# A change to a kernel

A Trainium2 kernel in Tile for eight cores. Each change is traced through the code before it is run; then its result is given, and at the end why.

## The inputs

From the reference program:

~~~python
kernel_name = 'mk_seq_postln_d1_jaxref_r8_0adee2'
~~~

The reference program's inputs, by name, type and shape, before any split over the cores:

~~~text
L0_attn_x: bfloat16 [4, 1024, 128]
L0_attn_Wq: bfloat16 [128, 128]
L0_attn_Wk: bfloat16 [128, 128]
L0_attn_Wv: bfloat16 [128, 128]
L0_attn_Wo: bfloat16 [128, 128]
L0_attn_Wg1: bfloat16 [128, 8]
L0_attn_Wg2: bfloat16 [8, 128]
L0_attn_ln_w: bfloat16 [128]
L0_attn_ln_b: bfloat16 [128]
L0_ffn_gate_w: bfloat16 [128, 8]
L0_ffn_Wg: bfloat16 [8, 128, 352]
L0_ffn_Wu: bfloat16 [8, 128, 352]
L0_ffn_Wd: bfloat16 [8, 352, 128]
L0_ffn_Sg: bfloat16 [128, 176]
L0_ffn_Su: bfloat16 [128, 176]
L0_ffn_Sd: bfloat16 [176, 128]
~~~

## The kernel

This version passes the check below.

~~~python
import numpy as np
import ml_dtypes
import concourse.bass as bass
import concourse.tile as tile
from concourse import mybir
from concourse.libnrt import (
    PhysicalAddress,
    get_dma_mask_from_physical,
    logical_to_physical_core_id,
)
BF = mybir.dt.bfloat16
FH = mybir.dt.float16
F32 = mybir.dt.float32
U32 = mybir.dt.uint32
ACT = mybir.ActivationFunctionType
ALU = mybir.AluOpType
EPS = 1e-5
NE = 8
NI = 352
NG = 2
TG = 256
NCH = 2
SC = 64.0
def input_shard_spec():
    return {"L0_attn_x": (("core_a", "core_b"), None, None)}
def _rope_tables():
    d = 8
    inv = 1.0 / 10000.0 ** (np.arange(0, d, 2, dtype=np.float32) / np.float32(d))
    pos = np.arange(1024, dtype=np.float32)
    ang = (pos[:, None] * inv[None, :].astype(np.float32)).astype(np.float32)
    cos = np.concatenate([np.cos(ang), np.cos(ang)], axis=-1)
    sin = np.concatenate([-np.sin(ang), np.sin(ang)], axis=-1)
    t = np.stack([cos, sin], axis=0).reshape(2, 2, 4, 128, 8) / 8.0
    own = t.transpose(1, 3, 0, 2, 4)
    pre = np.stack([np.zeros_like(own[0]), own[0]])
    t = np.stack([pre, own], axis=2).reshape(256, 128)
    return np.ascontiguousarray(t).astype(np.float16)
def _consts():
    ident = np.eye(128, dtype=np.float32)
    m = np.arange(128) % 64
    causal = (np.arange(64)[None, :] >= m[:, None]).astype(np.float32)
    p = np.arange(128)
    bd = (p[:, None] // 8 == p[None, :] // 8).astype(np.float32)
    cen = ident - 1.0 / 128
    return np.concatenate([ident, causal, bd, cen], axis=1).astype(np.float16)
def _identb():
    return np.eye(128, dtype=np.float32).astype(ml_dtypes.bfloat16)
def _consts32():
    p = np.arange(128)
    maskj = (((p[:, None] % 32) // 8) == np.arange(4)[None, :]).astype(np.float32)
    half = np.stack([(p < 64) * 0.5, (p >= 64) * 0.5], axis=1).astype(np.float32)
    iota8 = np.tile(np.arange(8, dtype=np.float32)[None, :], (128, 1))
    return np.concatenate([maskj, half, iota8], axis=1).astype(np.float32)
def kernel(tc, ins, outs):
    nc = tc.nc
    out = outs[0]
    x = ins["L0_attn_x"]
    Wq, Wk, Wv, Wo = (ins["L0_attn_" + n] for n in ("Wq", "Wk", "Wv", "Wo"))
    Wg1, Wg2 = ins["L0_attn_Wg1"], ins["L0_attn_Wg2"]
    ln_w, ln_b = ins["L0_attn_ln_w"], ins["L0_attn_ln_b"]
    gate_w = ins["L0_ffn_gate_w"]
    Wg, Wu, Wd = ins["L0_ffn_Wg"], ins["L0_ffn_Wu"], ins["L0_ffn_Wd"]
    Sg, Su, Sd = ins["L0_ffn_Sg"], ins["L0_ffn_Su"], ins["L0_ffn_Sd"]
    rope_d = nc.inline_tensor(_rope_tables(), name="rope_tab")
    const_d = nc.inline_tensor(_consts(), name="const_tab")
    identb_d = nc.inline_tensor(_identb(), name="identb_tab")
    const32_d = nc.inline_tensor(_consts32(), name="const32_tab")
    with (
        tc.sbuf_pool(name="w", bufs=1) as wp,
        tc.sbuf_pool(name="a", bufs=2) as ap,
        tc.sbuf_pool(name="h", bufs=4) as hp,
        tc.psum_pool(name="ps", bufs=7) as ps,
        tc.psum_pool(name="pd", bufs=1) as pd,
    ):
        x_all = wp.tile([128, 2, 4, 128], BF, name="x_all")
        rope = wp.tile([128, 2, 2, 4, 8], FH, name="rope")
        cst = wp.tile([128, 448], FH, name="cst")
        identb = wp.tile([128, 128], BF, name="identb")
        cst32 = wp.tile([128, 14], F32, name="cst32")
        wall = wp.tile([128, 384], BF, name="wall")
        w12 = wp.tile([128, 128], FH, name="w12")
        wo_sb = wp.tile([128, 128], BF, name="wo_sb")
        wg1_sb = wp.tile([128, 8], BF, name="wg1_sb")
        wg2_sb = wp.tile([8, 128], BF, name="wg2_sb")
        lnw_sb = wp.tile([128, 1], BF, name="lnw_sb")
        lnb_sb = wp.tile([128, 1], BF, name="lnb_sb")
        gw_sb = wp.tile([128, 8], BF, name="gw_sb")
        wg_sb = wp.tile([128, 24 * 128], BF, name="wg_sb")
        wu_sb = wp.tile([128, 24 * 128], BF, name="wu_sb")
        wd_sb = wp.tile([128, 24, 128], BF, name="wd_sb")
        recv = [wp.tile([128, 8, NCH * 128], BF, name=f"recv{g}") for g in range(NG)]
        warm = wp.tile([128, 1], F32, name="warm")
        nc.vector.memset(warm[:], 0.0)
        nc.sync.dma_start(
            out=x_all[:], in_=x[0].rearrange("(h p c) e -> p h c e", h=2, c=4)
        )
        nc.scalar.dma_start(out=identb[:], in_=identb_d[:, :])
        nc.scalar.activation(warm[:], warm[:], ACT.Silu)
        nc.gpsimd.dma_start(out=wall[:, 0:128], in_=Wq[:, :])
        nc.sync.dma_start(out=wall[:, 128:256], in_=Wk[:, :])
        ppe = nc.tensor.partition_id()
        hpe = ppe % 2
        pid = nc.sync.partition_id()
        nc.scalar.dma_start(out=wall[:, 256:384], in_=Wv[:, :])
        nc.sync.dma_start(
            out=rope[:].rearrange("p a b c e -> p (a b c e)"),
            in_=rope_d[bass.ds((pid % 2) * 128, 128), :],
        )
        nc.gpsimd.dma_start(out=cst[:], in_=const_d[:, :])
        nc.gpsimd.dma_start(out=cst32[:], in_=const32_d[:, :])
        nc.gpsimd.dma_start(out=wg1_sb[:], in_=Wg1[:, :])
        nc.gpsimd.dma_start(out=wg2_sb[:], in_=Wg2[:, :])
        nc.sync.dma_start(out=wo_sb[:], in_=Wo[:, :])
        nc.sync.dma_start(out=lnw_sb[:], in_=ln_w[:].rearrange("(p o) -> p o", o=1))
        nc.sync.dma_start(out=lnb_sb[:], in_=ln_b[:].rearrange("(p o) -> p o", o=1))
        nc.sync.dma_start(out=gw_sb[:], in_=gate_w[:, :])
        nc.vector.memset(wg_sb[:, 176:256], 0.0)
        nc.vector.memset(wu_sb[:, 176:256], 0.0)
        nc.vector.memset(wd_sb[:, 1, :], 0.0)
        nc.sync.dma_start(out=wg_sb[:, 0:176], in_=Sg[:, :])
        nc.sync.dma_start(out=wu_sb[:, 0:176], in_=Su[:, :])
        nc.sync.dma_start(out=wd_sb[:, 0, :], in_=Sd[0:128, :])
        nc.sync.dma_start(out=wd_sb[0:48, 1, :], in_=Sd[128:176, :])
        wdf = Wd[:, :, :].rearrange("e i h -> (e i) h")
        for hlf in range(2):
            es = slice(4 * hlf, 4 * hlf + 4)
            cs = slice(256 + 1408 * hlf, 256 + 1408 * hlf + 1408)
            nc.sync.dma_start(
                out=wg_sb[:, cs].rearrange("p (e i) -> p e i", e=4),
                in_=Wg[es, :, :].rearrange("e p i -> p e i"),
            )
            nc.sync.dma_start(
                out=wu_sb[:, cs].rearrange("p (e i) -> p e i", e=4),
                in_=Wu[es, :, :].rearrange("e p i -> p e i"),
            )
            nc.sync.dma_start(
                out=wd_sb[:, 2 + 11 * hlf : 13 + 11 * hlf, :],
                in_=wdf[1408 * hlf : 1408 * hlf + 1408, :].rearrange("(k p) h -> p k h", p=128),
            )
        ident = cst[:, 0:128]
        causal = cst[:, 128:192]
        bdm = cst[:, 192:320]
        cen = cst[:, 320:448]
        maskj = cst32[:, 0:4]
        half5 = cst32[:, 4:6]
        iota8 = cst32[:, 6:14]
        nhalf = wp.tile([128, 4], F32, name="nhalf")
        nc.gpsimd.memset(nhalf[:], -0.5)
        r1 = [wp.tile([128, NCH, 132], F32, name=f"r1{g}") for g in range(NG)]
        for g in range(NG):
            nc.gpsimd.memset(r1[g][:, :, 128:129], float(np.sqrt(128 * EPS)))
        lnw32 = wp.tile([128, 1], F32, name="lnw32")
        w1f = wp.tile([128, 128], F32, name="w1f")
        cen32 = wp.tile([128, 128], F32, name="cen32")
        nc.gpsimd.tensor_copy(lnw32[:], lnw_sb[:])
        nc.gpsimd.tensor_scalar(
            out=w1f[:], in0=wo_sb[:], scalar1=lnw32[:, 0:1], scalar2=None, op0=ALU.mult
        )
        nc.gpsimd.tensor_copy(cen32[:], cen)
        xflat = x_all[:].rearrange("p h c e -> p (h c e)")
        xT = wp.tile([128, 512], BF, name="xT")
        xpT = wp.tile([128, 512], BF, name="xpT")
        x_ps = ps.tile([128, 4, 128], BF, name="x_ps", tag="mm")
        for c in range(4):
            nc.tensor.transpose(x_ps[:, c, :], xflat[:, bass.ds(hpe * 512 + c * 128, 128)], identb[:])
        for g in range(NG):
            eng = nc.scalar.copy if g else nc.vector.tensor_copy
            eng(
                xT[:, g * TG : (g + 1) * TG].rearrange("e (p c) -> e p c", c=4),
                x_ps[:, :, g * 64 : (g + 1) * 64].rearrange("e c p -> e p c"),
            )
        xp_ps = ps.tile([128, 4, 128], BF, name="xp_ps", tag="mm")
        for c in range(4):
            nc.tensor.transpose(xp_ps[:, c, :], x_all[:, 0, c, :], identb[:])
        nc.vector.tensor_copy(
            xpT[:].rearrange("e (p c) -> e p c", c=4), xp_ps[:].rearrange("e c p -> e p c")
        )
        qk = [wp.tile([128, NCH, 2, 128], FH, name=f"qk{g}") for g in range(NG)]
        v2 = [wp.tile([128, NCH, 2, 128], FH, name=f"v2{g}") for g in range(NG)]
        gt = [wp.tile([128, NCH, 128], FH, name=f"gt{g}") for g in range(NG)]
        qkr = [wp.tile([128, NCH, 2, 128], FH, name=f"qkr{g}") for g in range(NG)]
        def proj(g):
            for c in range(NCH):
                pj = ps.tile([128, 384], F32, name=f"pj{g}{c}", tag="mm")
                o = (g * NCH + c) * 128
                nc.tensor.matmul(pj[:], lhsT=xT[:, o : o + 128], rhs=wall[:], start=True, stop=True)
                nc.scalar.activation(
                    qk[g][:, c].rearrange("p a e -> p (a e)"), pj[:, 0:256], ACT.Silu
                )
                pjs[g].append(pj)
                if g == 1:
                    for c2 in range(2):
                        nc.scalar.activation(
                            v2[g][:, c, c2, :], pj[:, 256:384], ACT.Copy, scale=half5[:, c2 : c2 + 1]
                        )
        pjs = [[], []]
        def v2_dve(g):
            for c in range(NCH):
                nc.vector.tensor_tensor(
                    out=v2[g][:, c],
                    in0=pjs[g][c][:, 256:384].unsqueeze(1).broadcast_to([128, 2, 128]),
                    in1=half5.unsqueeze(2).broadcast_to([128, 2, 128]),
                    op=ALU.mult,
                )
        def rope_apply(dst, src, which, cs, rep, nm):
            nch = cs.stop - cs.start
            cosb = rope[:, which, 0, cs, :].unsqueeze(2).broadcast_to([128, nch, rep, 8])
            sinv = rope[:, which, 1, cs, :]
            ta = wp.tile([128, nch, rep, 8], FH, name="ta" + nm)
            tb = wp.tile([128, nch, rep, 8], FH, name="tb" + nm)
            s3 = src.rearrange("p c (h d) -> p c h d", d=8)
            nc.vector.tensor_tensor(out=ta[:], in0=s3, in1=cosb, op=ALU.mult)
            for hh in range(2):
                nc.vector.tensor_tensor(
                    out=tb[:, :, :, 4 * hh : 4 * hh + 4],
                    in0=s3[:, :, :, 4 - 4 * hh : 8 - 4 * hh],
                    in1=sinv[:, :, 4 * hh : 4 * hh + 4].unsqueeze(2).broadcast_to([128, nch, rep, 4]),
                    op=ALU.mult,
                )
            nc.vector.tensor_tensor(
                out=dst.rearrange("p c (h d) -> p c h d", d=8), in0=ta[:], in1=tb[:], op=ALU.add
            )
        kp = wp.tile([128, 4, 128], FH, name="kp")
        vp = wp.tile([128, 4, 128], FH, name="vp")
        kpr = wp.tile([128, 4, 128], FH, name="kpr")
        def prefix_proj():
            for hf in range(2):
                pp = ps.tile([128, 2, 256], F32, name=f"pp{hf}", tag="mm")
                cs = slice(2 * hf, 2 * hf + 2)
                for c in range(2):
                    o = (2 * hf + c) * 128
                    nc.tensor.matmul(
                        pp[:, c, :], lhsT=xpT[:, o : o + 128], rhs=wall[:, 128:384], start=True, stop=True
                    )
                nc.scalar.activation(kp[:, cs, :], pp[:, :, 0:128], ACT.Silu)
                nc.scalar.activation(vp[:, cs, :], pp[:, :, 128:256], ACT.Copy, scale=0.5)
        aT = wp.tile([128, 128], F32, name="aT")
        w2 = wp.tile([128, 128], FH, name="w2")
        xb = wp.tile([128, 4, 128], F32, name="xb")
        bcol = wp.tile([128, 128], FH, name="bcol")
        def prep_w12():
            w1t_ps = ps.tile([8, 128], BF, name="w1t_ps", tag="mm")
            nc.tensor.transpose(w1t_ps[:], wg1_sb[:], identb[:])
            w1t = wp.tile([8, 128], BF, name="w1t")
            nc.scalar.copy(w1t[:], w1t_ps[:])
            w12_ps = ps.tile([128, 128], F32, name="w12_ps", tag="mm")
            nc.tensor.matmul(w12_ps[:], lhsT=w1t[:], rhs=wg2_sb[:], start=True, stop=True)
            nc.scalar.copy(w12[:], w12_ps[:])
        def gates(g):
            g_ps = ps.tile([128, NCH, 128], F32, name=f"g_ps{g}", tag="mm")
            for c in range(NCH):
                o = (g * NCH + c) * 128
                nc.tensor.matmul(
                    g_ps[:, c, :], lhsT=xT[:, o : o + 128], rhs=w12[:], start=True, stop=True
                )
            nc.scalar.activation(gt[g][:], g_ps[:], ACT.Tanh, scale=0.5)
        def prep_wo():
            aT_ps = ps.tile([128, 128], F32, name="aT_ps", tag="mm")
            nc.tensor.matmul(aT_ps[:], lhsT=w1f[:], rhs=cen32[:], start=True, stop=True)
            nc.scalar.copy(aT[:], aT_ps[:])
            b_ps = ps.tile([128, 1], F32, name="b_ps", tag="mm")
            nc.tensor.matmul(b_ps[:], lhsT=wo_sb[:], rhs=lnb_sb[:], start=True, stop=True)
            nc.scalar.copy(bcol[:], b_ps[:, 0:1].broadcast_to([128, 128]))
        def prep_wo2():
            w2_ps = ps.tile([128, 128], F32, name="w2_ps", tag="mm")
            nc.tensor.matmul(w2_ps[:], lhsT=aT[:], rhs=cen32[:], start=True, stop=True)
            nc.scalar.activation(w2[:], w2_ps[:], ACT.Copy, scale=SC)
            xb_ps = ps.tile([128, 4, 128], F32, name="xb_ps", tag="mm")
            for c in range(4):
                nc.tensor.matmul(
                    xb_ps[:, c, :], lhsT=xT[:, c * 128 : (c + 1) * 128], rhs=cen,
                    start=(c == 0), stop=False,
                )
                nc.tensor.matmul(
                    xb_ps[:, c, :], lhsT=bcol[:], rhs=cen, start=False, stop=(c == 3)
                )
            nc.scalar.copy(xb[:], xb_ps[:])
        x2T = [wp.tile([128, TG], FH, name=f"x2T{g}") for g in range(NG)]
        cw = [wp.tile([128, NCH, 8], FH, name=f"cw{g}") for g in range(NG)]
        xc = [wp.tile([128, 8, TG], FH, name=f"xc{g}") for g in range(NG)]
        def attn_a(g):
            rope_apply(
                qkr[g][:].rearrange("p c a e -> p c (a e)"),
                qk[g][:].rearrange("p c a e -> p c (a e)"),
                1,
                slice(2 * g, 2 * g + 2),
                32,
                f"o{g}",
            )
            yield
            t_ps = ps.tile([128, 2, NCH, 128], FH, name=f"t_ps{g}", tag="mm")
            qkT = ap.tile([128, 2, TG], FH, name=f"qkT{g}", tag="qkT")
            qbd = ap.tile([128, 4, TG], FH, name=f"qbd{g}", tag="qbd")
            for a in range(2):
                for c in range(NCH):
                    nc.tensor.transpose(t_ps[:, a, c, :], qkr[g][:, c, a, :], ident)
            for a in range(2):
                nc.scalar.copy(qkT[:, a, :], t_ps[:, a].rearrange("p c n -> p (c n)"))
            yield
            for j in range(4):
                nc.vector.tensor_scalar(
                    out=qbd[:, j, :], in0=qkT[:, 0, :], scalar1=maskj[:, j : j + 1], scalar2=None, op0=ALU.mult
                )
            yield
            em = ap.tile([128, 4, NCH, 4, 64], FH, name=f"em{g}", tag="em")
            def energy(r):
                rows = slice(32 * r, 32 * r + 32)
                e_ps = ps.tile([128, NCH, 4, 64], F32, name=f"e_ps{g}{r}", tag="mm")
                for c in range(NCH):
                    for c2 in range(2):
                        o = c * 128 + c2 * 64
                        nc.tensor.matmul(
                            e_ps[64 * c2 : 64 * c2 + 64, c, :, :],
                            lhsT=qkT[rows, 1, o : o + 64],
                            rhs=qbd[rows, :, o : o + 64],
                            start=True,
                            stop=True,
                        )
                cb = causal.unsqueeze(1).broadcast_to([128, 8, 64])
                src = e_ps[:].rearrange("p c j n -> p (c j) n")
                eng = nc.vector
                if r == 0 or (g == 1 and r == 1):
                    et = ap.tile([128, 8, 64], FH, name=f"et{g}{r}", tag="et")
                    nc.scalar.copy(et[:], src)
                    src = et[:]
                    if r == 0:
                        eng = nc.gpsimd
                eng.tensor_tensor(
                    out=em[:, r].rearrange("p c j n -> p (c j) n"), in0=src, in1=cb, op=ALU.mult
                )
            for r in range(4):
                energy(r)
                yield
            s_ps = ps.tile([128, 4, 32], F32, name=f"s_ps{g}", tag="mm")
            terms = [(kpr[:, c], vp[:, c], 4) for c in range(4)]
            for gg in range(g):
                terms += [(qkr[gg][:, c, 1], v2[gg][:, c, c2], 4) for c in range(NCH) for c2 in range(2)]
            terms += [(qkr[g][:, i // 2, 1], v2[g][:, i // 2, i % 2], 3 - i) for i in range(3)]
            for i, (kk, vv, n) in enumerate(terms):
                for r in range(4):
                    rows = slice(32 * r, 32 * r + 32)
                    nc.tensor.matmul(
                        s_ps[rows, 4 - n :, :],
                        lhsT=kk[:, rows],
                        rhs=vv[:, rows].unsqueeze(1).broadcast_to([128, n, 32]),
                        start=(i == 0),
                        stop=(i == len(terms) - 1),
                    )
            s_sb = ap.tile([128, 4, 32], FH, name=f"s_sb{g}", tag="s_sb")
            nc.scalar.copy(s_sb[:], s_ps[:])
            yield
            s_bd = ap.tile([128, 4, 4, 32], FH, name=f"s_bd{g}", tag="s_bd")
            nc.vector.tensor_tensor(
                out=s_bd[:],
                in0=s_sb[:].unsqueeze(2).broadcast_to([128, 4, 4, 32]),
                in1=bdm.rearrange("p (r e) -> p r e", r=4).unsqueeze(1).broadcast_to([128, 4, 4, 32]),
                op=ALU.mult,
            )
            yield
            og = ap.tile([128, NCH, 128], FH, name=f"og{g}", tag="og")
            o_ps = ps.tile([128, NCH, 128], F32, name=f"o_ps{g}", tag="mm")
            for c in range(NCH):
                for c2 in range(2):
                    o = c * 128 + c2 * 64
                    nc.tensor.matmul(
                        o_ps[64 * c2 : 64 * c2 + 64, c, :],
                        lhsT=qkT[:, 0, o : o + 64],
                        rhs=s_bd[:, 2 * c + c2].rearrange("p r e -> p (r e)"),
                        start=(c == 0),
                        stop=False,
                    )
            hs = [4 * r + j for r in ((1, 2, 3, 0) if g == 0 else (2, 3, 0, 1)) for j in range(4)]
            for h in hs:
                for c in range(NCH):
                    for c2 in range(2):
                        nc.tensor.matmul(
                            o_ps[64 * c2 : 64 * c2 + 64, c, 8 * h : 8 * h + 8],
                            lhsT=em[:, h // 4, c, h % 4, :],
                            rhs=v2[g][:, c, c2, 8 * h : 8 * h + 8],
                            start=False,
                            stop=(h == hs[-1] and c == NCH - 1),
                        )
            yield
            nc.vector.scalar_tensor_tensor(
                out=og[:], in0=gt[g][:], scalar=1.0, in1=o_ps[:], op0=ALU.add, op1=ALU.mult
            )
            ogT_ps = ps.tile([128, NCH, 128], FH, name=f"ogT_ps{g}", tag="mm")
            for c in range(NCH):
                nc.tensor.transpose(ogT_ps[:, c, :], og[:, c, :], ident)
            ogT = ap.tile([128, TG], FH, name=f"ogT{g}", tag="ogT")
            nc.scalar.copy(ogT[:], ogT_ps[:].rearrange("p c n -> p (c n)"))
            rs1 = ln_rs(lambda c: og[:, c, :], f"a{g}", SC * SC)[1]
            yield
            y_ps = ps.tile([128, NCH, 128], F32, name=f"y_ps{g}", tag="mm")
            for c in range(NCH):
                nc.tensor.matmul(
                    y_ps[:, c, :], lhsT=ogT[:, c * 128 : (c + 1) * 128], rhs=w2[:], start=True, stop=True
                )
            yield
            ss = ap.tile([128, NCH], F32, name=f"ss{g}", tag="ss")
            sq = ap.tile([128, NCH, 132], BF, name=f"sq{g}", tag="sq")
            rs2 = ap.tile([128, NCH], F32, name=f"rs2{g}", tag="rs2")
            for c in range(NCH):
                nc.vector.scalar_tensor_tensor(
                    out=r1[g][:, c, 0:128],
                    in0=y_ps[:, c, :],
                    scalar=rs1[:, c : c + 1],
                    in1=xb[:, g * NCH + c, :],
                    op0=ALU.mult,
                    op1=ALU.add,
                )
                nc.scalar.activation(
                    sq[:, c, 0:129], r1[g][:, c, 0:129], ACT.Square,
                    scale=float(1.0 / np.sqrt(128.0)), accum_out=ss[:, c : c + 1],
                )
            nc.gpsimd.tensor_tensor(out=rs2[:], in0=ss[:], in1=nhalf[:, 0:NCH], op=ALU.pow)
            yield
            x2 = ap.tile([128, NCH, 128], FH, name=f"x2{g}", tag="x2")
            x2T_ps = ps.tile([128, NCH, 128], FH, name=f"x2T_ps{g}", tag="mm")
            for c in range(NCH):
                nc.scalar.activation(x2[:, c, :], r1[g][:, c, 0:128], ACT.Copy, scale=rs2[:, c : c + 1])
                nc.tensor.transpose(x2T_ps[:, c, :], x2[:, c, :], ident)
            nc.scalar.copy(
                x2T[g][:].rearrange("f (ch p) -> f ch p", ch=2),
                x2T_ps[:].rearrange("f c (n ch) -> f ch (c n)", ch=2),
            )
            l_ps = ps.tile([128, NCH, 8], F32, name=f"l_ps{g}", tag="mm")
            for c in range(NCH):
                nc.tensor.matmul(
                    l_ps[:, c, :], lhsT=x2T[g][:, c * 128 : (c + 1) * 128], rhs=gw_sb[:], start=True, stop=True
                )
            attn_state[g] = l_ps
        attn_state = {}
        def attn_b(g, xoff):
            l_ps = attn_state[g]
            lg = ap.tile([128, NCH, 8], F32, name=f"lg{g}", tag="lg")
            nc.vector.tensor_copy(lg[:], l_ps[:])
            mx = ap.tile([128, NCH, 8], F32, name=f"mx{g}", tag="mx")
            ix = ap.tile([128, NCH, 8], U32, name=f"ix{g}", tag="ix")
            for c in range(NCH):
                nc.vector.max(out=mx[:, c, :], in_=lg[:, c, :])
            dl = ap.tile([128, NCH], F32, name=f"dl{g}", tag="dl")
            nc.gpsimd.tensor_tensor(out=dl[:], in0=mx[:, :, 0], in1=mx[:, :, 1], op=ALU.subtract)
            th = ap.tile([128, NCH], F32, name=f"th{g}", tag="th")
            nc.scalar.activation(th[:], dl[:], ACT.Tanh, scale=0.5)
            pr = ap.tile([128, NCH, 2], F32, name=f"pr{g}", tag="pr")
            nc.gpsimd.tensor_scalar(out=pr[:, :, 0], in0=th[:], scalar1=0.5, scalar2=0.5, op0=ALU.mult, op1=ALU.add)
            nc.gpsimd.tensor_scalar(out=pr[:, :, 1], in0=th[:], scalar1=-0.5, scalar2=0.5, op0=ALU.mult, op1=ALU.add)
            for c in range(NCH):
                nc.vector.max_index(out=ix[:, c, :], in_max=mx[:, c, :], in_values=lg[:, c, :])
            ixf = ap.tile([128, NCH, 2], F32, name=f"ixf{g}", tag="ixf")
            nc.vector.tensor_copy(ixf[:], ix[:, :, 0:2])
            eq = ap.tile([128, NCH, 2, 8], F32, name=f"eq{g}", tag="eq")
            nc.vector.tensor_tensor(
                out=eq[:],
                in0=ixf[:].unsqueeze(3).broadcast_to([128, NCH, 2, 8]),
                in1=iota8.unsqueeze(1).unsqueeze(1).broadcast_to([128, NCH, 2, 8]),
                op=ALU.is_equal,
            )
            nc.vector.tensor_tensor(
                out=eq[:], in0=eq[:], in1=pr[:].unsqueeze(3).broadcast_to([128, NCH, 2, 8]), op=ALU.mult
            )
            nc.vector.tensor_tensor(out=cw[g][:], in0=eq[:, :, 0, :], in1=eq[:, :, 1, :], op=ALU.add)
            yield
            for ep in range(4):
                cb_ps = ps.tile([128, 2, TG], F32, name=f"cb{g}{ep}", tag="mm")
                for k in range(2):
                    for c in range(NCH):
                        nc.tensor.matmul(
                            cb_ps[:, k, c * 128 : (c + 1) * 128],
                            lhsT=cw[g][:, c, 2 * ep + k : 2 * ep + k + 1].broadcast_to([128, 128]),
                            rhs=ident,
                            start=True,
                            stop=True,
                        )
                src, eng = cb_ps[:], nc.vector
                if ep in xoff:
                    cbs = ap.tile([128, 2, TG], FH, name=f"cbs{g}{ep}", tag="cbs")
                    nc.scalar.copy(cbs[:], cb_ps[:])
                    src, eng = cbs[:], nc.gpsimd
                eng.tensor_tensor(
                    out=xc[g][:, 2 * ep : 2 * ep + 2, :],
                    in0=src,
                    in1=x2T[g][:].unsqueeze(1).broadcast_to([128, 2, TG]),
                    op=ALU.mult,
                )
                yield
        def ln_rs(src, nm, vscale):
            st = ap.tile([128, NCH, 6], F32, name="st" + nm, tag="st")
            mv = ap.tile([128, NCH, 2], F32, name="mv" + nm, tag="mv")
            rs = ap.tile([128, NCH], F32, name="rs" + nm, tag="rs")
            for c in range(NCH):
                nc.vector.bn_stats(st[:, c, :], src(c))
            for c in range(NCH):
                nc.vector.bn_aggr(mv[:, c, :], st[:, c, :])
            ve = ap.tile([128, NCH], F32, name="ve" + nm, tag="ve")
            nc.vector.tensor_scalar(
                out=ve[:], in0=mv[:, :, 1], scalar1=float(vscale), scalar2=EPS, op0=ALU.mult, op1=ALU.add
            )
            nc.gpsimd.tensor_tensor(out=rs[:], in0=ve[:], in1=nhalf[:, 0:NCH], op=ALU.pow)
            return mv, rs
        res = [wp.tile([128, NCH, 128], BF, name=f"res{g}") for g in range(NG)]
        def moe(g, off):
            d_ps = None
            pend = []
            def down():
                nonlocal d_ps
                i0, ht = pend.pop(0)
                if i0 == 0:
                    d_ps = pd.tile([128, NCH, 128], F32, name=f"d{g}", tag="d")
                    for c in range(NCH):
                        nc.tensor.matmul(
                            d_ps[:, c, :], lhsT=x2T[g][:, c * 128 : (c + 1) * 128], rhs=ident,
                            start=(c == 0), stop=False,
                        )
                for k in range(2):
                    for c in range(NCH):
                        nc.tensor.matmul(
                            d_ps[:, c, :],
                            lhsT=ht[:, k, c * 128 : (c + 1) * 128],
                            rhs=wd_sb[:, i0 + k, :],
                            start=False,
                            stop=(i0 + k == 23 and c == NCH - 1),
                        )
            for pi in range(12):
                gp = ps.tile([128, 2, TG], F32, name=f"gp{g}{pi}", tag="mm")
                up = ps.tile([128, 2, TG], F32, name=f"up{g}{pi}", tag="mm")
                for k in range(2):
                    i = 2 * pi + k
                    nc.tensor.matmul(
                        gp[:, k, :], lhsT=wg_sb[:, i * 128 : (i + 1) * 128], rhs=x2T[g][:], start=True, stop=True
                    )
                for k in range(2):
                    i = 2 * pi + k
                    wu_i = wu_sb[:, i * 128 : (i + 1) * 128]
                    if i < 2:
                        nc.tensor.matmul(up[:, k, :], lhsT=wu_i, rhs=x2T[g][:], start=True, stop=True)
                        continue
                    e0 = (i - 2) * 128 // NI
                    e1 = ((i - 1) * 128 - 1) // NI
                    nc.tensor.matmul(up[:, k, :], lhsT=wu_i, rhs=xc[g][:, e1, :], start=True, stop=True)
                    if e0 != e1:
                        b = e1 * NI - (i - 2) * 128
                        nc.tensor.matmul(
                            up[0:b, k, :], lhsT=wu_i[:, 0:b], rhs=xc[g][:, e0, :], start=True, stop=True
                        )
                sg = hp.tile([128, 2, TG], BF, name=f"sg{g}{pi}", tag=f"sg{g}")
                nc.scalar.activation(sg[:], gp[:], ACT.Silu)
                ht = hp.tile([128, 2, TG], BF, name=f"ht{g}{pi}", tag=f"ht{g}")
                if pi in off:
                    us = hp.tile([128, 2, TG], BF, name=f"us{g}{pi}", tag="us")
                    nc.scalar.copy(us[:], up[:])
                    nc.gpsimd.tensor_tensor(out=ht[:], in0=us[:], in1=sg[:], op=ALU.mult)
                else:
                    nc.vector.tensor_tensor(out=ht[:], in0=up[:], in1=sg[:], op=ALU.mult)
                pend.append((2 * pi, ht))
                if len(pend) > 2:
                    down()
                yield
            while pend:
                down()
            mv3, rs3 = ln_rs(lambda c: d_ps[:, c, :], f"c{g}", 1.0)
            for c in range(NCH):
                nc.vector.tensor_scalar(
                    out=res[g][:, c, :], in0=d_ps[:, c, :], scalar1=mv3[:, c, 0:1], scalar2=rs3[:, c : c + 1],
                    op0=ALU.subtract, op1=ALU.mult,
                )
        out_f = out[:, :, :].rearrange("b n e -> (b n) e")
        o4 = out_f.rearrange("(r g p c) e -> g p r (c e)", r=8, g=NG, c=NCH)
        def send(cc, g):
            nc.sync.dma_start(out=o4[g][:, 0, :], in_=res[g][:].rearrange("p c e -> p (c e)"))
            for arm in tc.SwitchCoreId([mybir.EngineType.Pool], n=128):
                rank = arm.logical % 8
                base = logical_to_physical_core_id(arm.logical - rank)
                tgt = PhysicalAddress.from_phys(base)
                if rank:
                    cc.remote_dma(
                        recv[g][:, rank, :],
                        res[g][:].rearrange("p c e -> p (c e)"),
                        remote_sem=cc.sems[g],
                        pid=tgt.pnc,
                        routing_id=tgt.rid,
                        dma_engine_mask=get_dma_mask_from_physical(arm.pa.phys, base),
                    )
                else:
                    if g == 0:
                        cc.wait_entry_barrier(synchronizes=[recv[0][:]])
                    tot = 0
                    for r in range(1, 8):
                        src = logical_to_physical_core_id(arm.logical + r)
                        tot += get_dma_mask_from_physical(src, base).bit_count()
                    cc.wait_inc(cc.sems[g], tot, acquire=[recv[g][:]])
            nc.sync.dma_start(out=o4[g][:, 1:8, :], in_=recv[g][:, 1:8, :])
        def drain(gen):
            for _ in gen:
                pass
        def step(gen, n=1):
            for _ in range(n):
                if next(gen, "end") == "end":
                    return False
            return True
        a0, a1 = attn_a(0), attn_a(1)
        b0, b1 = attn_b(0, (2, 3)), attn_b(1, (1, 2, 3))
        proj(0)
        prefix_proj()
        step(a0)
        step(a0)
        rope_apply(kpr[:], kp[:], 0, slice(0, 4), 16, "p")
        step(a0)
        v2_dve(0)
        prep_w12()
        step(a0)
        step(a0)
        step(a0)
        step(a0)
        step(a0)
        gates(0)
        step(a0)
        step(a0)
        prep_wo()
        prep_wo2()
        drain(a0)
        step(b0)
        proj(1)
        drain(b0)
        gates(1)
        drain(a1)
        drain(b1)
        for g in range(NG):
            nc.gpsimd.memset(recv[g][:], 0.0)
        with tc.collective(
            replica_groups=[list(range(8))], shared_outs=[r[:] for r in recv], sems=NG
        ) as cc:
            m0, m1 = moe(0, ()), moe(1, ())
            drain(m0)
            send(cc, 0)
            drain(m1)
            send(cc, 1)
~~~

## The check

Each version is built for the chip and then run in the instruction-level simulator with its race detector on. The run must end, and the outputs must be finite and agree with the reference within bounds. A version can fail by a data race, a semaphore race, a deadlock, NaN or inf, wrong values, a read of memory that it has not written, or a refusal by the build. The simulator fills memory that was never written with NaN and refuses most reads of bytes that still belong to an earlier tile. Tile gives a tile its slot at its first write; tiles of one tag take their slots in the order in which the code first writes them, while other ready work may be reordered; a deadlock over slots is found when the kernel is built. The race detector takes semaphore waits and drains, with what follows from them, as order. Queue order serves between TensorE's matmuls and transposes, except in the row-tile case below; on another engine it does not order a compute instruction's write after an earlier compute instruction's read, whatever the distance. It also counts as data races, when nothing orders them, two engines on one PSUM bank and 32-partition quadrant, reads included; two matmuls from different row tiles of one tiling mode into one bank and quadrant; and two Pool instructions in which different Q7 cores both read or both write the same 16 partitions, the cores being counted from each operand's start partition. A wait on an engine's compute instruction covers its earlier compute instructions. Most reads of SBUF or PSUM bytes last written under another tensor's name are refused, padding included.

## Change 1, to the kernel above

~~~diff
--- before.py
+++ after.py
@@ -69,9 +69,11 @@
         tc.sbuf_pool(name="w", bufs=1) as wp,
         tc.sbuf_pool(name="a", bufs=2) as ap,
         tc.sbuf_pool(name="h", bufs=4) as hp,
-        tc.psum_pool(name="ps", bufs=7) as ps,
+        tc.psum_pool(name="px", bufs=4) as px,
+        tc.psum_pool(name="py", bufs=3) as py,
         tc.psum_pool(name="pd", bufs=1) as pd,
     ):
+        pp_ = [px, py]
         x_all = wp.tile([128, 2, 4, 128], BF, name="x_all")
         rope = wp.tile([128, 2, 2, 4, 8], FH, name="rope")
         cst = wp.tile([128, 448], FH, name="cst")
@@ -160,7 +162,7 @@
         xflat = x_all[:].rearrange("p h c e -> p (h c e)")
         xT = wp.tile([128, 512], BF, name="xT")
         xpT = wp.tile([128, 512], BF, name="xpT")
-        x_ps = ps.tile([128, 4, 128], BF, name="x_ps", tag="mm")
+        x_ps = px.tile([128, 4, 128], BF, name="x_ps", tag="mm")
         for c in range(4):
             nc.tensor.transpose(x_ps[:, c, :], xflat[:, bass.ds(hpe * 512 + c * 128, 128)], identb[:])
         for g in range(NG):
@@ -169,7 +171,7 @@
                 xT[:, g * TG : (g + 1) * TG].rearrange("e (p c) -> e p c", c=4),
                 x_ps[:, :, g * 64 : (g + 1) * 64].rearrange("e c p -> e p c"),
             )
-        xp_ps = ps.tile([128, 4, 128], BF, name="xp_ps", tag="mm")
+        xp_ps = py.tile([128, 4, 128], BF, name="xp_ps", tag="mm")
         for c in range(4):
             nc.tensor.transpose(xp_ps[:, c, :], x_all[:, 0, c, :], identb[:])
         nc.vector.tensor_copy(
@@ -181,7 +183,7 @@
         qkr = [wp.tile([128, NCH, 2, 128], FH, name=f"qkr{g}") for g in range(NG)]
         def proj(g):
             for c in range(NCH):
-                pj = ps.tile([128, 384], F32, name=f"pj{g}{c}", tag="mm")
+                pj = pp_[g].tile([128, 384], F32, name=f"pj{g}{c}", tag="mm")
                 o = (g * NCH + c) * 128
                 nc.tensor.matmul(pj[:], lhsT=xT[:, o : o + 128], rhs=wall[:], start=True, stop=True)
                 nc.scalar.activation(
@@ -225,7 +227,7 @@
         kpr = wp.tile([128, 4, 128], FH, name="kpr")
         def prefix_proj():
             for hf in range(2):
-                pp = ps.tile([128, 2, 256], F32, name=f"pp{hf}", tag="mm")
+                pp = py.tile([128, 2, 256], F32, name=f"pp{hf}", tag="mm")
                 cs = slice(2 * hf, 2 * hf + 2)
                 for c in range(2):
                     o = (2 * hf + c) * 128
@@ -239,15 +241,15 @@
         xb = wp.tile([128, 4, 128], F32, name="xb")
         bcol = wp.tile([128, 128], FH, name="bcol")
         def prep_w12():
-            w1t_ps = ps.tile([8, 128], BF, name="w1t_ps", tag="mm")
+            w1t_ps = py.tile([8, 128], BF, name="w1t_ps", tag="mm")
             nc.tensor.transpose(w1t_ps[:], wg1_sb[:], identb[:])
             w1t = wp.tile([8, 128], BF, name="w1t")
             nc.scalar.copy(w1t[:], w1t_ps[:])
-            w12_ps = ps.tile([128, 128], F32, name="w12_ps", tag="mm")
+            w12_ps = py.tile([128, 128], F32, name="w12_ps", tag="mm")
             nc.tensor.matmul(w12_ps[:], lhsT=w1t[:], rhs=wg2_sb[:], start=True, stop=True)
             nc.scalar.copy(w12[:], w12_ps[:])
         def gates(g):
-            g_ps = ps.tile([128, NCH, 128], F32, name=f"g_ps{g}", tag="mm")
+            g_ps = pp_[g].tile([128, NCH, 128], F32, name=f"g_ps{g}", tag="mm")
             for c in range(NCH):
                 o = (g * NCH + c) * 128
                 nc.tensor.matmul(
@@ -255,17 +257,17 @@
                 )
             nc.scalar.activation(gt[g][:], g_ps[:], ACT.Tanh, scale=0.5)
         def prep_wo():
-            aT_ps = ps.tile([128, 128], F32, name="aT_ps", tag="mm")
+            aT_ps = py.tile([128, 128], F32, name="aT_ps", tag="mm")
             nc.tensor.matmul(aT_ps[:], lhsT=w1f[:], rhs=cen32[:], start=True, stop=True)
             nc.scalar.copy(aT[:], aT_ps[:])
-            b_ps = ps.tile([128, 1], F32, name="b_ps", tag="mm")
+            b_ps = py.tile([128, 1], F32, name="b_ps", tag="mm")
             nc.tensor.matmul(b_ps[:], lhsT=wo_sb[:], rhs=lnb_sb[:], start=True, stop=True)
             nc.scalar.copy(bcol[:], b_ps[:, 0:1].broadcast_to([128, 128]))
         def prep_wo2():
-            w2_ps = ps.tile([128, 128], F32, name="w2_ps", tag="mm")
+            w2_ps = py.tile([128, 128], F32, name="w2_ps", tag="mm")
             nc.tensor.matmul(w2_ps[:], lhsT=aT[:], rhs=cen32[:], start=True, stop=True)
             nc.scalar.activation(w2[:], w2_ps[:], ACT.Copy, scale=SC)
-            xb_ps = ps.tile([128, 4, 128], F32, name="xb_ps", tag="mm")
+            xb_ps = py.tile([128, 4, 128], F32, name="xb_ps", tag="mm")
             for c in range(4):
                 nc.tensor.matmul(
                     xb_ps[:, c, :], lhsT=xT[:, c * 128 : (c + 1) * 128], rhs=cen,
@@ -288,24 +290,29 @@
                 f"o{g}",
             )
             yield
-            t_ps = ps.tile([128, 2, NCH, 128], FH, name=f"t_ps{g}", tag="mm")
+            t_ps = pp_[g].tile([128, 2, NCH, 128], FH, name=f"t_ps{g}", tag="mm")
             qkT = ap.tile([128, 2, TG], FH, name=f"qkT{g}", tag="qkT")
             qbd = ap.tile([128, 4, TG], FH, name=f"qbd{g}", tag="qbd")
             for a in range(2):
                 for c in range(NCH):
                     nc.tensor.transpose(t_ps[:, a, c, :], qkr[g][:, c, a, :], ident)
-            for a in range(2):
-                nc.scalar.copy(qkT[:, a, :], t_ps[:, a].rearrange("p c n -> p (c n)"))
-            yield
+            nc.scalar.copy(qkT[:, 1, :], t_ps[:, 1].rearrange("p c n -> p (c n)"))
             for j in range(4):
-                nc.vector.tensor_scalar(
-                    out=qbd[:, j, :], in0=qkT[:, 0, :], scalar1=maskj[:, j : j + 1], scalar2=None, op0=ALU.mult
-                )
+                if j % 2:
+                    nc.scalar.activation(
+                        qbd[:, j, :], t_ps[:, 0].rearrange("p c n -> p (c n)"), ACT.Copy, scale=maskj[:, j : j + 1]
+                    )
+                else:
+                    nc.vector.tensor_scalar(
+                        out=qbd[:, j, :], in0=t_ps[:, 0].rearrange("p c n -> p (c n)"),
+                        scalar1=maskj[:, j : j + 1], scalar2=None, op0=ALU.mult,
+                    )
+            nc.scalar.copy(qkT[:, 0, :], t_ps[:, 0].rearrange("p c n -> p (c n)"))
             yield
             em = ap.tile([128, 4, NCH, 4, 64], FH, name=f"em{g}", tag="em")
             def energy(r):
                 rows = slice(32 * r, 32 * r + 32)
-                e_ps = ps.tile([128, NCH, 4, 64], F32, name=f"e_ps{g}{r}", tag="mm")
+                e_ps = pp_[g].tile([128, NCH, 4, 64], F32, name=f"e_ps{g}{r}", tag="mm")
                 for c in range(NCH):
                     for c2 in range(2):
                         o = c * 128 + c2 * 64
@@ -331,7 +338,7 @@
             for r in range(4):
                 energy(r)
                 yield
-            s_ps = ps.tile([128, 4, 32], F32, name=f"s_ps{g}", tag="mm")
+            s_ps = pp_[g].tile([128, 4, 32], F32, name=f"s_ps{g}", tag="mm")
             terms = [(kpr[:, c], vp[:, c], 4) for c in range(4)]
             for gg in range(g):
                 terms += [(qkr[gg][:, c, 1], v2[gg][:, c, c2], 4) for c in range(NCH) for c2 in range(2)]
@@ -358,18 +365,8 @@
             )
             yield
             og = ap.tile([128, NCH, 128], FH, name=f"og{g}", tag="og")
-            o_ps = ps.tile([128, NCH, 128], F32, name=f"o_ps{g}", tag="mm")
-            for c in range(NCH):
-                for c2 in range(2):
-                    o = c * 128 + c2 * 64
-                    nc.tensor.matmul(
-                        o_ps[64 * c2 : 64 * c2 + 64, c, :],
-                        lhsT=qkT[:, 0, o : o + 64],
-                        rhs=s_bd[:, 2 * c + c2].rearrange("p r e -> p (r e)"),
-                        start=(c == 0),
-                        stop=False,
-                    )
-            hs = [4 * r + j for r in ((1, 2, 3, 0) if g == 0 else (2, 3, 0, 1)) for j in range(4)]
+            o_ps = pp_[g].tile([128, NCH, 128], F32, name=f"o_ps{g}", tag="mm")
+            hs = [4 * r + j for r in ((1, 2, 3, 0) if g == 0 else (2, 3, 1, 0)) for j in range(4)]
             for h in hs:
                 for c in range(NCH):
                     for c2 in range(2):
@@ -377,21 +374,31 @@
                             o_ps[64 * c2 : 64 * c2 + 64, c, 8 * h : 8 * h + 8],
                             lhsT=em[:, h // 4, c, h % 4, :],
                             rhs=v2[g][:, c, c2, 8 * h : 8 * h + 8],
-                            start=False,
-                            stop=(h == hs[-1] and c == NCH - 1),
+                            start=(h == hs[0] and c == 0),
+                            stop=False,
                         )
+            for c in range(NCH):
+                for c2 in range(2):
+                    o = c * 128 + c2 * 64
+                    nc.tensor.matmul(
+                        o_ps[64 * c2 : 64 * c2 + 64, c, :],
+                        lhsT=qkT[:, 0, o : o + 64],
+                        rhs=s_bd[:, 2 * c + c2].rearrange("p r e -> p (r e)"),
+                        start=False,
+                        stop=(c == NCH - 1),
+                    )
             yield
             nc.vector.scalar_tensor_tensor(
                 out=og[:], in0=gt[g][:], scalar=1.0, in1=o_ps[:], op0=ALU.add, op1=ALU.mult
             )
-            ogT_ps = ps.tile([128, NCH, 128], FH, name=f"ogT_ps{g}", tag="mm")
+            ogT_ps = pp_[g].tile([128, NCH, 128], FH, name=f"ogT_ps{g}", tag="mm")
             for c in range(NCH):
                 nc.tensor.transpose(ogT_ps[:, c, :], og[:, c, :], ident)
             ogT = ap.tile([128, TG], FH, name=f"ogT{g}", tag="ogT")
             nc.scalar.copy(ogT[:], ogT_ps[:].rearrange("p c n -> p (c n)"))
             rs1 = ln_rs(lambda c: og[:, c, :], f"a{g}", SC * SC)[1]
             yield
-            y_ps = ps.tile([128, NCH, 128], F32, name=f"y_ps{g}", tag="mm")
+            y_ps = pp_[g].tile([128, NCH, 128], F32, name=f"y_ps{g}", tag="mm")
             for c in range(NCH):
                 nc.tensor.matmul(
                     y_ps[:, c, :], lhsT=ogT[:, c * 128 : (c + 1) * 128], rhs=w2[:], start=True, stop=True
@@ -416,15 +423,20 @@
             nc.gpsimd.tensor_tensor(out=rs2[:], in0=ss[:], in1=nhalf[:, 0:NCH], op=ALU.pow)
             yield
             x2 = ap.tile([128, NCH, 128], FH, name=f"x2{g}", tag="x2")
-            x2T_ps = ps.tile([128, NCH, 128], FH, name=f"x2T_ps{g}", tag="mm")
-            for c in range(NCH):
-                nc.scalar.activation(x2[:, c, :], r1[g][:, c, 0:128], ACT.Copy, scale=rs2[:, c : c + 1])
+            x2T_ps = pp_[g].tile([128, NCH, 128], FH, name=f"x2T_ps{g}", tag="mm")
+            for c in range(NCH):
+                if c == 0:
+                    nc.vector.tensor_scalar(
+                        out=x2[:, c, :], in0=r1[g][:, c, 0:128], scalar1=rs2[:, c : c + 1], scalar2=None, op0=ALU.mult
+                    )
+                else:
+                    nc.scalar.activation(x2[:, c, :], r1[g][:, c, 0:128], ACT.Copy, scale=rs2[:, c : c + 1])
                 nc.tensor.transpose(x2T_ps[:, c, :], x2[:, c, :], ident)
             nc.scalar.copy(
                 x2T[g][:].rearrange("f (ch p) -> f ch p", ch=2),
                 x2T_ps[:].rearrange("f c (n ch) -> f ch (c n)", ch=2),
             )
-            l_ps = ps.tile([128, NCH, 8], F32, name=f"l_ps{g}", tag="mm")
+            l_ps = pp_[g].tile([128, NCH, 8], F32, name=f"l_ps{g}", tag="mm")
             for c in range(NCH):
                 nc.tensor.matmul(
                     l_ps[:, c, :], lhsT=x2T[g][:, c * 128 : (c + 1) * 128], rhs=gw_sb[:], start=True, stop=True
@@ -440,12 +452,9 @@
             for c in range(NCH):
                 nc.vector.max(out=mx[:, c, :], in_=lg[:, c, :])
             dl = ap.tile([128, NCH], F32, name=f"dl{g}", tag="dl")
-            nc.gpsimd.tensor_tensor(out=dl[:], in0=mx[:, :, 0], in1=mx[:, :, 1], op=ALU.subtract)
+            nc.vector.tensor_tensor(out=dl[:], in0=mx[:, :, 0], in1=mx[:, :, 1], op=ALU.subtract)
             th = ap.tile([128, NCH], F32, name=f"th{g}", tag="th")
             nc.scalar.activation(th[:], dl[:], ACT.Tanh, scale=0.5)
-            pr = ap.tile([128, NCH, 2], F32, name=f"pr{g}", tag="pr")
-            nc.gpsimd.tensor_scalar(out=pr[:, :, 0], in0=th[:], scalar1=0.5, scalar2=0.5, op0=ALU.mult, op1=ALU.add)
-            nc.gpsimd.tensor_scalar(out=pr[:, :, 1], in0=th[:], scalar1=-0.5, scalar2=0.5, op0=ALU.mult, op1=ALU.add)
             for c in range(NCH):
                 nc.vector.max_index(out=ix[:, c, :], in_max=mx[:, c, :], in_values=lg[:, c, :])
             ixf = ap.tile([128, NCH, 2], F32, name=f"ixf{g}", tag="ixf")
@@ -457,13 +466,18 @@
                 in1=iota8.unsqueeze(1).unsqueeze(1).broadcast_to([128, NCH, 2, 8]),
                 op=ALU.is_equal,
             )
-            nc.vector.tensor_tensor(
-                out=eq[:], in0=eq[:], in1=pr[:].unsqueeze(3).broadcast_to([128, NCH, 2, 8]), op=ALU.mult
-            )
-            nc.vector.tensor_tensor(out=cw[g][:], in0=eq[:, :, 0, :], in1=eq[:, :, 1, :], op=ALU.add)
+            ea = ap.tile([128, NCH, 8], F32, name=f"ea{g}", tag="ea")
+            eb = ap.tile([128, NCH, 8], F32, name=f"eb{g}", tag="eb")
+            nc.vector.tensor_tensor(out=ea[:], in0=eq[:, :, 0, :], in1=eq[:, :, 1, :], op=ALU.add)
+            nc.vector.tensor_tensor(out=eb[:], in0=eq[:, :, 0, :], in1=eq[:, :, 1, :], op=ALU.subtract)
+            for c in range(NCH):
+                nc.vector.scalar_tensor_tensor(
+                    out=cw[g][:, c, :], in0=eb[:, c, :], scalar=th[:, c : c + 1], in1=ea[:, c, :],
+                    op0=ALU.mult, op1=ALU.add,
+                )
             yield
             for ep in range(4):
-                cb_ps = ps.tile([128, 2, TG], F32, name=f"cb{g}{ep}", tag="mm")
+                cb_ps = pp_[g].tile([128, 2, TG], F32, name=f"cb{g}{ep}", tag="mm")
                 for k in range(2):
                     for c in range(NCH):
                         nc.tensor.matmul(
@@ -473,17 +487,16 @@
                             start=True,
                             stop=True,
                         )
-                src, eng = cb_ps[:], nc.vector
+                xo = xc[g][:, 2 * ep : 2 * ep + 2, :]
+                x2b = x2T[g][:].unsqueeze(1).broadcast_to([128, 2, TG])
                 if ep in xoff:
                     cbs = ap.tile([128, 2, TG], FH, name=f"cbs{g}{ep}", tag="cbs")
-                    nc.scalar.copy(cbs[:], cb_ps[:])
-                    src, eng = cbs[:], nc.gpsimd
-                eng.tensor_tensor(
-                    out=xc[g][:, 2 * ep : 2 * ep + 2, :],
-                    in0=src,
-                    in1=x2T[g][:].unsqueeze(1).broadcast_to([128, 2, TG]),
-                    op=ALU.mult,
-                )
+                    nc.scalar.activation(cbs[:], cb_ps[:], ACT.Copy, scale=0.5)
+                    nc.gpsimd.tensor_tensor(out=xo, in0=cbs[:], in1=x2b, op=ALU.mult)
+                else:
+                    nc.vector.scalar_tensor_tensor(
+                        out=xo, in0=cb_ps[:], scalar=0.5, in1=x2b, op0=ALU.mult, op1=ALU.mult
+                    )
                 yield
         def ln_rs(src, nm, vscale):
             st = ap.tile([128, NCH, 6], F32, name="st" + nm, tag="st")
@@ -500,6 +513,10 @@
             nc.gpsimd.tensor_tensor(out=rs[:], in0=ve[:], in1=nhalf[:, 0:NCH], op=ALU.pow)
             return mv, rs
         res = [wp.tile([128, NCH, 128], BF, name=f"res{g}") for g in range(NG)]
+        def mpool(g, pi):
+            if g == 0:
+                return py if pi >= 8 and pi % 2 else px
+            return py if pi % 2 else px
         def moe(g, off):
             d_ps = None
             pend = []
@@ -523,8 +540,9 @@
                             stop=(i0 + k == 23 and c == NCH - 1),
                         )
             for pi in range(12):
-                gp = ps.tile([128, 2, TG], F32, name=f"gp{g}{pi}", tag="mm")
-                up = ps.tile([128, 2, TG], F32, name=f"up{g}{pi}", tag="mm")
+                pool = mpool(g, pi)
+                gp = pool.tile([128, 2, TG], F32, name=f"gp{g}{pi}", tag="mm")
+                up = pool.tile([128, 2, TG], F32, name=f"up{g}{pi}", tag="mm")
                 for k in range(2):
                     i = 2 * pi + k
                     nc.tensor.matmul(
@@ -602,12 +620,12 @@
         a0, a1 = attn_a(0), attn_a(1)
         b0, b1 = attn_b(0, (2, 3)), attn_b(1, (1, 2, 3))
         proj(0)
+        step(a0)
         prefix_proj()
         step(a0)
-        step(a0)
+        v2_dve(0)
         rope_apply(kpr[:], kp[:], 0, slice(0, 4), 16, "p")
         step(a0)
-        v2_dve(0)
         prep_w12()
         step(a0)
         step(a0)
@@ -621,8 +639,8 @@
         prep_wo2()
         drain(a0)
         step(b0)
+        drain(b0)
         proj(1)
-        drain(b0)
         gates(1)
         drain(a1)
         drain(b1)
~~~

### Trace

1. The diff, in order.
   - The PSUM pool `ps` (7 slots) becomes `px` (4) and `py` (3), with `pp_ = [px, py]`; `pd` stays at 1.
   - `x_ps` goes to `px`. `xp_ps`, `pp`, and the prep tiles go to `py`. `pj`, `g_ps` and every attention tile go to `pp_[g]`.
   - `attn_a`: `qbd` is now made straight from `t_ps[:, 0]`, odd `j` on ScalarE and even `j` on VectorE. `qkT[:, 0]` is copied last, and one `yield` is gone.
   - `o_ps`: the `em` matmuls now come first and hold the start flag; the `s_bd` matmuls come last. `hs` for g=1 becomes (2,3,1,0).
   - `x2` chunk 0 moves to VectorE.
   - `attn_b`: `dl` moves to VectorE, `pr` goes, `ea` and `eb` (bufs 2) come in, and `cw` is formed from `th`. A factor 0.5 is applied where `xc` is made.
   - `moe` picks its pool by `mpool`.
   - The driver moves a `step(a0)`, `v2_dve(0)` and `drain(b0)`.

2. Does any tile still name the removed `ps`? The tiles are x, xp, pj, pp, w1t, w12, g, aT, b, w2, xb, t, e, s, o, ogT, y, x2T, l, cb, gp and up; each has a changed line. The banks are 4 + 3 + 1 = 8, all that PSUM has. The largest tiles, such as `cb_ps` and `gp`, take 2*256*4 = 2048 bytes, one bank.

3. The lost `yield` shifts every `step(a0)`. New yields: 1 rope, 2 `t_ps` and `qbd`, 3 to 6 energies, 7 `s_ps`, 8 `s_bd`, 9 `o_ps`, 10 `og`/`ogT`/`rs1`, 11 `y_ps`, 12 `r1`.
   Driver: step 1, `prefix_proj`, step 2, `v2_dve(0)`, rope of `kp`, step 3, `prep_w12`, five steps (4 to 8), `gates(0)`, steps 9 and 10, then `prep_wo` and `prep_wo2`, then the drain.
   Does any step read ahead of its writer in the code? `kpr` needs `kp`: `prefix_proj` precedes it. Step 7 reads `kpr`, `vp` and `v2[0]`, all written by then. Step 10 reads `gt[0]`: `gates(0)` stands before it. Step 11 reads `w2` and step 12 reads `xb`; both belong to the drain, after `prep_wo2`. One step more would have put `y_ps` ahead of `w2`, but the count stops at 10.

4. Can slots deadlock? First writes in `px`: x_ps, pj00, pj01, t_ps0, then e_ps00 on the slot of x_ps, whose two readers are earlier. e_ps01 takes the slot of pj00, which frees after its Silu and `v2_dve(0)`; neither needs a later `px` tile.
   A middle stretch: s_ps0, g_ps0, o_ps0, ogT0. `og` reads o_ps0 and needs `gt[0]`, from g_ps0, which was placed earlier.
   In `py`: xp, pp0, pp1, w1t, w12, aT, b, w2, xb, pj10, pj11, g_ps1, t_ps1. Each is emptied by a copy that needs only earlier tiles; `w2_ps` needs `aT`, copied from an earlier one. For g=1, `v2` is written by ScalarE inside `proj`, so no held pj waits for a later call.
   The last stretch: `moe` takes a pair, gp and up, from one pool. gp frees on its Silu, and up on the product with `sg`, which needs only gp. With three `py` slots, pi=9 takes two and gp of pi=11 the third; up of pi=11 waits for gp of pi=9, already complete. No cycle forms.

5. `t_ps` is one 1024-byte tile in one bank, read by two engines: `nc.scalar.activation(... t_ps[:, 0] ...)` and `nc.vector.tensor_scalar(... in0=t_ps[:, 0] ...)`. Is that a bank conflict? The Trainium skill's PSUM page states that ScalarE and VectorE reads of one bank and quadrant collide, so an order is needed. Tile orders any pair of two engines on one bank within a tensor, reads included, so semaphores separate them. Operands: fp16 reads from PSUM are allowed at 2-byte alignment, and `maskj` is a float32 [128,1] pointer, fit for both `scale` and `scalar1`. Outputs are SBUF. All four `j` and both halves of `qkT` are written before `energy` reads them in the code.

6. Accumulation in `o_ps`. Start is `h == hs[0] and c == 0`: two matmuls, c2=0 on partitions 0-63 and c2=1 on 64-127, each 8 columns wide. As the PSUM page has it, such a matmul clears the bits over the whole bank for the quadrants written. For g=0, hs[0]=4: columns 32-39 of c=0 are overwritten and their bits set. Then c=1 of head 4 goes without start onto clear bits: overwrite. A middle head, 9, lands on columns 72-79, also clear. The last head is 3. Sixteen heads times 8 columns fill 128 columns for both c.
   The `s_bd` matmuls then have start=False over all 128 columns, where every bit is set, so they add. Is a second start able to wipe c=0 when c=1 begins? No: the flag needs c == 0, and each half gets it once. For g=1 the list 2,3,1,0 still has every r once. These contract over all 128 partitions, so no two row tiles meet.

7. Values of `cw`. Before: eq0*(0.5+0.5t) + eq1*(0.5-0.5t). Now: (eq0-eq1)*t + (eq0+eq1), exactly twice that. Does each reader halve it? `cw` is read only by the `cb_ps` matmuls. The `xoff` path has `scale=0.5`, the other `scalar=0.5`; each multiplies by `x2b` once. Both branches are covered, for xoff (2,3) and (1,2,3).
   `scalar_tensor_tensor` has one PSUM input, `cb_ps`, with `x2b` in SBUF. `th[:, c:c+1]` is float32.

8. `x2[:, 0]` on VectorE reads `r1` and the float32 `rs2` from Pool; Tile's semaphores carry that dependence, and the ScalarE write covers chunk 1. `dl` on VectorE reads `mx`, of the same engine; the Trainium skill says queueing is not enough for a read after a write there, and Tile tracks that too. `ea` and `eb` have two tiles each on two slots, so no reuse arises. Removing the Pool `pr` drops only its own reads.

9. Moving `drain(b0)` before `proj(1)`: b0 needs `cw[0]`, `x2T[0]` and `px` slots only, and `l_ps0` is written by `drain(a0)`. The collective and its semaphores are untouched.

10. Weighing: step counts, slots, flags and scaling all close. The riskiest new access is `t_ps` read by ScalarE and VectorE in one bank, closed by Tile's bank ordering within a tensor; next is the start flag in `o_ps`, closed by `start=(h == hs[0] and c == 0)`. The forecast is that the version passes.

Verdict before the run: it passes the check (chance of passing: 90 in 100).

### Result

The version passed the check.

## Why change 1 passed

A near version read memory that it had not written, or went out of bounds:

~~~text
concourse.bass_interp.WorkerFailure: Worker process crashed during simulation: 1 (exit code 1), 2 (exit code 1), 3 (exit code 1), 4 (exit code 1), 5 (exit code 1), 6 (exit code 1), 7 (exit code 1), 8 (exit code 1)
Worker 1 raised RuntimeError: Attempt to read data for sbuf tensor w2_203 (id: 45) accessed memory that's uninitialized
(The other workers' errors are in this exception's `raised`, and on stderr.)
~~~

From that version to this one:

~~~diff
--- before.py
+++ after.py
@@ -636,5 +636,4 @@
         step(a0)
         step(a0)
-        step(a0)
         prep_wo()
         prep_wo2()
~~~

The attention generator and the driver must agree on how many times `a0` is resumed before `prep_wo()` and `prep_wo2()`. The change deletes one `yield`, the one between the `qkT` copies and the `qbd` loop, so each later piece of `attn_a` comes one step earlier. Piece 10 now forms `og`, `ogT` and `rs1`. Piece 11 writes `y_ps` with `rhs=w2[:]`. `w2` is written in `prep_wo2()` by `nc.scalar.activation(w2[:], w2_ps[:], ACT.Copy, scale=SC)`.

The driver makes 1 + 1 + 1 + 5 + 2 = 10 steps before `prep_wo()`, so piece 11 runs in `drain(a0)`, after the write. Before the change, ten steps ended at `o_ps`, and an eleventh would have reached only `og`. That spare step is gone.

The near version has an eleventh `step(a0)` there. Its message names `w2_203` as uninitialized. The only read of `w2` is that `y_ps` matmul, so the tie is firm. The rule comes from the check and the message: memory must be written before it is read. Tile draws dependences from the order in which the code accesses a tile, so a read placed ahead of its only writer gets no wait for it.

How the passing version behaves on a chip is not run.

The trace in hindsight. The forecast was right. Step 3 decided it: it counted ten steps and said "One step more would have put `y_ps` ahead of `w2`", which is the near version's failure. Step 8 is false where it says removing `pr` "drops only its own reads": two Pool writes of `pr` and the VectorE multiply that read it go too. Step 9 is false in "b0 needs `cw[0]`, `x2T[0]` and `px` slots only": the drained part also reads `ident` and takes `cbs` slots. Step 3 is too wide in "The lost `yield` shifts every `step(a0)`": the first step still runs the rope piece alone. None of these changes the outcome. The pass settles, for the simulator, the doubts about slots, the shared `t_ps` bank, the start flag in `o_ps` and the halved weights.

To carry over. When a change removes or adds a `yield` in a generator that the driver advances by counted steps, renumber its pieces and check that each tile read in a piece is written earlier in the resulting order.
